# Transformer encoder and decoder with relative-bias attention and feed-forward in float32

A Trainium2 kernel in Tile, and a series of changes to it. Each change is traced through the code, then its result is given.

The kernel encodes 77 memory tokens per batch and runs a decoder layer over eight blocks of 512 tokens: causal self-attention, cross-attention and a feed-forward part. The order of issue is fixed by hand: the self-attention stream runs the lists `ahead`, `light`, `jobs` and `late` unit by unit, and in the feed-forward phase `cross(x + 1)` gives each of 56 slots a list of stages that runs before that slot's feed-forward product. Weight products in that phase use a 2 × 2 block scheme of seven products (`ONE`, `TWO`), accumulated in two chains of PSUM banks, so that a partial sum stays open across several slots. PSUM is one eight-bank tile; `bank()` and `start_turn()` hand out its banks, so the order of calls in the code decides who owns a bank. Semaphores follow from the data dependencies in that order.

## The inputs

The reference program's inputs, by name, type and shape:

~~~text
x: float32 [2, 2048, 512]
ctx_1024: float32 [2, 77, 512]
L0_xattn_enc_in_w: float32 [1536, 512]
L0_xattn_enc_in_b: float32 [1536]
L0_xattn_enc_out_w: float32 [512, 512]
L0_xattn_enc_out_b: float32 [512]
L0_xattn_enc_ff1_w: float32 [2048, 512]
L0_xattn_enc_ff1_b: float32 [2048]
L0_xattn_enc_ff2_w: float32 [512, 2048]
L0_xattn_enc_ff2_b: float32 [512]
L0_xattn_enc_n1_s: float32 [512]
L0_xattn_enc_n1_b: float32 [512]
L0_xattn_enc_n2_s: float32 [512]
L0_xattn_enc_n2_b: float32 [512]
L0_xattn_enc_rel: float32 [256, 16]
L0_xattn_dec_sa_in_w: float32 [1536, 512]
L0_xattn_dec_sa_in_b: float32 [1536]
L0_xattn_dec_sa_out_w: float32 [512, 512]
L0_xattn_dec_sa_out_b: float32 [512]
L0_xattn_dec_ca_in_w: float32 [1536, 512]
L0_xattn_dec_ca_in_b: float32 [1536]
L0_xattn_dec_ca_out_w: float32 [512, 512]
L0_xattn_dec_ca_out_b: float32 [512]
L0_xattn_dec_ff1_w: float32 [2048, 512]
L0_xattn_dec_ff1_b: float32 [2048]
L0_xattn_dec_ff2_w: float32 [512, 2048]
L0_xattn_dec_ff2_b: float32 [512]
L0_xattn_dec_n1_s: float32 [512]
L0_xattn_dec_n1_b: float32 [512]
L0_xattn_dec_n2_s: float32 [512]
L0_xattn_dec_n2_b: float32 [512]
L0_xattn_dec_n3_s: float32 [512]
L0_xattn_dec_n3_b: float32 [512]
L0_xattn_dec_rel_self: float32 [256, 16]
L0_xattn_dec_rel_cross: float32 [256, 16]
~~~

## The kernel

This version passes the check below. Parts that the changes do not touch are left out, as marked.

~~~python
import math
from contextlib import ExitStack
import concourse.bass as bass
import concourse.tile as tile
from concourse import mybir
from concourse.bass import ts
from concourse.masks import make_identity
from concourse._compat import with_exitstack
F32 = mybir.dt.float32
AF = mybir.ActivationFunctionType
ALU = mybir.AluOpType
AX = mybir.AxisListType
PSUM = bass.MemoryType.PSUM
DRAM = bass.MemoryType.DRAM
P = 128
B, T, S, D = 2, 2048, 77, 512
H, HD, DFF = 16, 32, 2048
NC = D // P
NF = DFF // P
HC = P // HD
MB = 512
NMB = T // MB
TB = MB // P
EPS = 1e-6
SCALE = 1.0 / math.sqrt(HD)
NEG = -1e30
LOWEST = -3.0e38
_VECS = [
# ... lines 29 to 34 left out
_COL, NVEC = {}, 0
# ... lines 36 to 38 left out
_ROWS = ["enc_bv", "enc_out_b", "enc_ff2_b", "sa_bv", "dec_sa_out_b", "ca_bv", "dec_ca_out_b", "dec_ff2_b"]
LT = 384
RB = 32
NREL = 2 * P - 1
@with_exitstack
def tile_encoder_decoder(ctx: ExitStack, tc: tile.TileContext, ins, out):
# ... lines 45 to 48 left out
    def wchunk(name, c0, n=D):
        return ins[name][:, c0 : c0 + n].rearrange("(c p) o -> p c o", p=P)
    const = ctx.enter_context(tc.tile_pool(name="const", bufs=1))
    dram = ctx.enter_context(tc.tile_pool(name="dram", bufs=1, space=DRAM))
    ident = const.tile([P, P], F32, name="ident")
    make_identity(nc, ident)
    mhalf = const.tile([P, TB], F32, name="mhalf")
    qbias = const.tile([P, NC], F32, name="qbias")
    nc.gpsimd.memset(mhalf, -0.5)
    vecs = const.tile([P, NVEC], F32, name="vecs")
    ckT_d = dram.tile([P, NC, B * S], F32, name="ckT_d")
    cv_d = dram.tile([S, B, D], F32, name="cv_d")
    def vec(name, i):
        c = _COL[name] + i
        return vecs[:, c : c + 1]
    def row_into(t, name):
        i = _ROWS.index(name)
        nc.sync.dma_start(t, ins["rows"][i : i + 1, :].to_broadcast([P, D]))
    tz = [dram.tile([H, RB + 1, LT], F32, name=f"tz{m}", tag=f"tz{m}") for m in (0, 2)]
    tz.insert(1, None)
    tzg = [dram.tile([P + 1, LT], F32, name=f"tzg{g}", tag=f"tzg{g}") for g in range(NC)]
    def make_bias(m, rel, v):
        nc.vector.memset(v[:, m, :], 0.0)
        nc.vector.tensor_scalar(v[:, m, P : P + NREL], rel[:, m, :], rel[:, m, 0:1], None, ALU.subtract)
        nc.sync.dma_start(tz[m][:, :RB, :], v[:, m : m + 1, :].to_broadcast([H, RB, LT]))
    def self_load(rel):
        for r in range(HC):
            table = ins["rel"][1].rearrange("(g r) u -> r g u", r=HC)[r : r + 1, :, :P]
            nc.sync.dma_start(rel[r * RB : (r + 1) * RB], table.to_broadcast([RB, NC, P]))
    def self_bias(rel, v, g):
        nc.vector.tensor_scalar(v[:, g, P : 2 * P], rel[:, g, :], rel[:, g, 0:1], None, ALU.subtract)
        nc.sync.dma_start(tzg[g][:P, :], v[:, g, :])
# ... lines 81 to 88 left out
        def done(o, mm):
            nc.vector.tensor_scalar(dst[:, o, : mm.shape[1]], mm, vec(name, o), SCALE, ALU.add, ALU.mult)
        return done
    def k_done(dst, name):
        def done(o, mm):
            nc.scalar.activation(dst[:, o, : mm.shape[1]], mm, AF.Identity, bias=vec(name, NC + o))
# ... lines 95 to 104 left out
    y1 = [
        [dram.tile([P, TB, D], F32, name=f"y1_{b}_{m}", tag=f"y1_{b}_{m}") for m in range(NMB)]
        for b in range(B)
    ]
    nT3_d = dram.tile([P, NC, MB], F32, name="nT3_d")
    with (
        tc.tile_pool(name="ac", bufs=1) as ac,
        tc.tile_pool(name="asb", bufs=1) as sb,
        tc.tile_pool(name="asm", bufs=3) as sm,
        tc.tile_pool(name="aps", bufs=1, space=PSUM) as ps,
        tc.manual_schedule(),
    ):
        kT = ac.tile([P, NC, T], F32, name="kT")
        vv = ac.tile([P, T // P, D], F32, name="vv")
        pp = ac.tile([P, 2 * HC * T], F32, name="pp")
        END = 2 * HC * T
        nTt = ac.tile([P, NC, MB], F32, name="nT")
        wbt = ac.tile([P, NC, D], F32, name="wbig")
        pts_all = ac.tile([P, 8, HC * P], F32, name="pts")
        oT_all = ac.tile([P, 6, TB * P], F32, name="oT")
        bv = ac.tile([P, D], F32, name="row_sa_bv")
        bo = ac.tile([P, D], F32, name="row_dec_sa_out_b")
        psum = ps.tile([P, 8, 512], F32, name="psum")
# ... lines 128 to 136 left out
        def rows4(r):
            return slice(r * HD, (r + 1) * HD)
        nTs, qTs, ots, sums_of = {}, {}, {}, {}
        wbig, xs, xr = {}, {}, {}
        def small_w(c0, name="dec_sa_in_wT"):
            w = sb.tile([P, NC, P], F32, name="wqk", tag="wqk", bufs=2)
# ... lines 143 to 152 left out
        def q_job(b, m, g):
            def run(w):
# ... lines 155 to 157 left out
                q = sb.tile([P, MB], F32, name="q", tag="q", bufs=3)
# ... lines 159 to 192 left out
        def residual_load(b, m, t, place=None):
            x1 = sb.tile([P, D], F32, name="xr", tag="xr", bufs=2) if place is None else place
            xr[b, m, t] = x1
            nc.sync.dma_start(x1, x_rows[b, m, :, t, :])
        def residual_add(b, m, t):
            x1 = xr[b, m, t]
            nc.gpsimd.tensor_tensor(x1, x1, bo, ALU.add)
        def residual(b, m, t):
            residual_load(b, m, t)
            residual_add(b, m, t)
        def norm_load(b, m, t, place=None):
            x1 = sb.tile([P, D], F32, name="xt", tag="xt", bufs=2) if place is None else place
            nc.sync.dma_start(x1, x_rows[b, m, :, t, :])
            xs[b, m, t] = x1
        def norm_stats(b, m, t):
            x1 = xs[b, m, t]
            st = sm.tile([P, 6], F32, name="bnst", tag="bnst")
            mv = sm.tile([P, 2], F32, name="bnmv", tag="bnmv")
            nc.vector.bn_stats(st, x1)
            nc.vector.bn_aggr(mv, st)
            rs = sm.tile([P, 2], F32, name="rstd", tag="rstd")
            nc.vector.tensor_scalar_add(rs[:, 0:1], mv[:, 1:2], EPS)
            nc.gpsimd.tensor_tensor(rs[:, 1:2], rs[:, 0:1], mhalf[:, 0:1], ALU.pow)
            xs[b, m, t] = x1, mv, rs
        def norm_center(b, m, t):
            x1, mv, rs = xs[b, m, t]
            xs[b, m, t] = x1
            engine = nc.gpsimd if (b, m) != (0, 0) else nc.vector
            engine.tensor_scalar(x1, x1, mv[:, 0:1], rs[:, 1:2], ALU.subtract, ALU.mult)
        def norm_turn(b, m, t, apart=False):
            xn = xs.pop((b, m, t))
            if t == 0:
                nTs[b, m] = nTt
            nT = nTs[b, m]
            pts = [bank()] * NC
            if apart:
                pts[0] = bank()
            for c in range(NC):
                nc.tensor.transpose(pts[c][:, ts(c, P)], xn[:, ts(c, P)], ident)
            for c in range(NC):
                d, pt = nT[:, c, ts(t, P)], pts[c]
                sc, bi = vec("dec_n1_s", c), vec("dec_n1_b", c)
                if apart and c:
                    nc.scalar.activation(d, pt[:, ts(c, P)], AF.Identity, bias=bi, scale=sc)
                else:
                    nc.vector.tensor_scalar(d, pt[:, ts(c, P)], sc, bi, ALU.mult, ALU.add)
        def pieces(i):
            n = i + 1
            if n % 4 == 1 and n > 1:
                sizes = [4] * ((n - 5) // 4) + [3, 2]
            else:
                sizes = [4] * (n // 4) + ([n % 4] if n % 4 else [])
            out, k0 = [], 0
            for s in sizes:
                out.append((k0, s))
                k0 += s
            return out
        units = [(b, m, g, t) for b in range(B) for m in range(NMB) for g in range(NC) for t in range(TB)]
        stream = [(n, k0, kn) for n, u in enumerate(units) for k0, kn in pieces(u[1] * TB + u[3])]
        state = {}
        biases = {}
        def load_bias(b, m, g):
            bi = sb.tile([P, HC, 2 * P], F32, name="bias", tag="bias", bufs=2)
            flat = tzg[g].rearrange("a t -> (a t)")
            for r0 in range(0, P, RB):
                o = P - 1 - r0
                heads = flat[o : o + P * LT].rearrange("(h x) -> h x", x=RB * LT)
                skew = heads[:, : RB * (LT - 1)].rearrange("h (b u) -> b h u", u=LT - 1)
                nc.sync.dma_start(bi[r0 : r0 + RB], skew[:, :, : 2 * P])
            biases[b, m, g] = bi
        def probabilities(n):
            w = (units[n][1] + 1) * MB
            at = END - HC * w if n % 2 else 0
            return [pp[:, at + r * w : at + (r + 1) * w] for r in range(HC)]
        late_exps = []
        def exps(k):
            for _ in range(min(k, len(late_exps))):
                late_exps.pop(0)[1]()
        def scores(n, k0, kn):
            b, m, g, t = units[n]
            i = m * TB + t
            if k0 == 0:
                state[n] = {
                    "p": probabilities(n),
                    "mx": sm.tile([P, HC, 8], F32, name="mx", tag="mx"),
                    "nm": sm.tile([P, HC], F32, name="nm", tag="nm"),
                    "col": 0,
                }
                if t == 0:
                    sums_of[b, m, g] = sm.tile([P, TB, HC], F32, name="sums", tag="sums")
# ... lines 283 to 309 left out
            st["col"] = c
            if not last:
                return
            nc.vector.tensor_reduce(st["nm"], st["mx"][:, :, :c], AX.X, ALU.max, negate=True)
            for r in range(HC):
                p, nm, to = st["p"][r][:, : (i + 1) * P], st["nm"][:, r : r + 1], sums_of[b, m, g][:, t, r : r + 1]
                def run(p=p, nm=nm, to=to):
                    nc.scalar.activation(p, p, AF.Exp, bias=nm, accum_out=to)
# ... lines 318 to 322 left out
        def turn(pieces):
            first = units[pieces[0][0]][1] == 0
            loads = []
            for n, k0, kn in pieces:
# ... lines 327 to 329 left out
                else:
                    loads += [[(n, k, r) for r in range(HC)] for k in ks]
            for o, load in enumerate(loads):
                pt = bank()
                pts = in_turn("pts", pts_all).rearrange("p (x q) -> p x q", q=P)
                for x, (n, k, r) in enumerate(load):
                    nc.tensor.transpose(pt[:, ts(x, P)], state[n]["p"][r][:, ts(k, P)], ident)
                    got[n, k, r] = pts[:, x, :]
# ... lines 338 to 345 left out
        def values(n, k0, kn):
            b, m, g, t = units[n]
            i = m * TB + t
            for k in range(k0, k0 + kn):
                ot = psum[:, 7, :].rearrange("p (t q) -> p t q", q=P)
                for r in range(HC):
# ... lines 352 to 354 left out
                    )
                if t == TB - 1 and k == i:
                    o = ots[b, m, g] = in_turn("oT", oT_all)
                    (nc.vector.tensor_copy if m else nc.scalar.copy)(o, psum[:, 7, :])
        ri_of = [const.tile([P, RB], F32, name=f"ri{i}") for i in range(2)]
        for t in ri_of:
            nc.vector.memset(t, 1.0)
        rec_d = [dram.tile([HC, 2 * TB, HC, RB], F32, name=f"rec{i}", tag=f"rec{i}") for i in range(2)]
        def spread(b, m, g):
            ri, d = ri_of[g % 2], rec_d[g % 2]
            nc.vector.reciprocal(ri[:, : TB * HC], sums_of[b, m, g].rearrange("p t r -> p (t r)"))
            rt = sm.tile([P, RB], F32, name="rt", tag="rt", bufs=2)
# ... lines 367 to 371 left out
            rb = sm.tile([P, TB, HC, HD], F32, name="rirows", tag="rirows", bufs=1).rearrange("p t r d -> p (t r d)")
# ... lines 373 to 378 left out
        def divide(b, m, g):
            ri = sm.tile([P, TB, HC], F32, name="ri", tag="ri", bufs=2)
            nc.vector.reciprocal(ri, sums_of[b, m, g])
            rows = sm.tile([P, TB, HC, HD], F32, name="rirows", tag="rirows", bufs=1)
# ... lines 383 to 390 left out
        def encoder():
            NS = B * S
            at = [HC * MB * 2]
            def area(width, parts=P, n=None):
                o = at[0] if n is None else n
                if n is None:
                    at[0] += width
                return pp[:parts, o : o + width]
            def chunks(a):
                return a.rearrange("p (c n) -> p c n", c=NC)
            nTa = chunks(area(NC * NS))
            o0 = at[0]
            qTa, kTa, oTa = chunks(area(NC * NS)), chunks(area(NC * NS)), chunks(area(NC * NS))
            vva = area(B * D, S).rearrange("p (b d) -> p b d", b=B)
# ... lines 405 to 410 left out
            cva = area(B * D, S, o0 + NC * NS).rearrange("p (b d) -> p b d", b=B)
            assert at[0] <= 12288 - B * D
            e = pp[:S, 12288 - B * D : 12288].rearrange("p (b d) -> p b d", b=B)
            def weight(i, view):
# ... lines 415 to 417 left out
            def load_row(name):
                i = _ROWS.index(name)
                nc.sync.dma_start(row, ins["rows"][i : i + 1, :].to_broadcast([S, D]))
            def ff2_chunk(i):
                return ins["enc_ff2_wT"][i * D : (i + 1) * D, :].rearrange("(c p) o -> p c o", p=P)
            ws = {}
            keep = {}
            def stats():
                for b in range(B):
                    st = sm.tile([P, 6], F32, name="bnst", tag="bnst")
                    mv = sm.tile([P, 2], F32, name="emv", tag="emv", bufs=2)
                    nc.vector.bn_stats(st[:S], e[:, b, :])
                    nc.vector.bn_aggr(mv[:S], st[:S])
                    rs = sm.tile([P, 2], F32, name="ers", tag="ers", bufs=2)
# ... lines 432 to 464 left out
            def score(b):
# ... lines 466 to 473 left out
                mx = sm.tile([P, HC, NC], F32, name="emx", tag="emx", bufs=2)
# ... lines 475 to 482 left out
            def exp(b):
                nc.scalar.activation(pra[b], pra[b], AF.Exp)
            def normalize(b):
                pr = pra[b].rearrange("p (h k) -> p h k", k=S)
                su = sm.tile([P, H], F32, name="esu", tag="esu", bufs=2)
# ... lines 488 to 507 left out
            def relu(f, mm):
                nc.vector.tensor_scalar(hTa[:, f, :], mm, vec("enc_ff1_b", f), 0.0, ALU.add, ALU.max)
            def add_row():
                for b in range(B):
                    nc.gpsimd.tensor_tensor(e[:, b, :], e[:, b, :], row, ALU.add)
# ... lines 513 to 522 left out
            def stage():
                project(ws["q"], q_done(qTa, "enc_in_b"))
                ws["o"] = weight(1, wchunk("enc_out_wT", 0))
# ... lines 526 to 537 left out
            def stage():
                score(0)
                add_row()
            yield stage
            def stage():
                exp(0)
                score(1)
            yield stage
            def stage():
                normalize(0)
                exp(1)
# ... lines 549 to 551 left out
            def stage():
                times_v(0)
                turn_p(1)
            yield stage
            def stage():
                rows_of(oTa, 0, 0, ws["o"], e[:, 0, :], e[:, 0, :])
                times_v(1)
            yield stage
            def stage():
                rows_of(oTa, 0, 1, ws["o"], e[:, 1, :], e[:, 1, :])
                load_row("enc_ff2_b")
# ... lines 563 to 601 left out
        def norm_stages(y, n, row, place, done):
            keep = {}
            def stats():
                st = sm.tile([P, 6], F32, name="bnst", tag="bnst")
                mv = sm.tile([P, 2], F32, name="cmv", tag="cmv", bufs=4)
                rs = sm.tile([P, 3], F32, name="crs", tag="crs", bufs=4)
                nc.vector.bn_stats(st, y())
                nc.vector.bn_aggr(mv, st)
                nc.vector.tensor_scalar_add(rs[:, 0:1], mv[:, 1:2], EPS)
                nc.gpsimd.tensor_tensor(rs[:, 1:2], rs[:, 0:1], mhalf[:, 0:1], ALU.pow)
                nc.gpsimd.tensor_scalar(rs[:, 2:3], mv[:, 0:1], rs[:, 1:2], -1.0, ALU.mult, ALU.mult)
                keep.update(rs=rs)
            def center():
                xn = keep["xn"] = place()
                rs = keep["rs"]
                nc.scalar.activation(xn, y(), AF.Identity, bias=rs[:, 2:3], scale=rs[:, 1:2])
            def add():
                nc.gpsimd.tensor_tensor(y(), y(), row, ALU.add)
            def turned():
                xn, pt, dst = keep["xn"], bank(), done()
                for c in range(NC):
                    nc.tensor.transpose(pt[:, ts(c, P)], xn[:, ts(c, P)], ident)
                for c in range(NC):
                    sc, bi = vec(f"dec_{n}_s", c), vec(f"dec_{n}_b", c)
                    nc.scalar.activation(dst[:, c, :], pt[:, ts(c, P)], AF.Identity, bias=bi, scale=sc)
            return stats, center, turned, add
# ... lines 628 to 632 left out
        def attend_stages(q, kTc, v, y, biased, pr, pts, place, w_o, bi=None):
            prh = pr.rearrange("p (h k) -> p h k", k=S)
            by_r = pr.rearrange("p (g r k) -> p g r k", r=HC, k=S)
            keep = {}
            def score():
                mx = sm.tile([P, NC, HC], F32, name="cmx", tag="cmx", bufs=3)
                banks = [bank() for _ in range(HC)]
                for g in range(NC):
                    for r in range(HC):
                        nc.tensor.matmul(
                            banks[r][:, ts(g, S)], q(g)[rows4(r)], kTc[rows4(r), g, :], start=True, stop=True
                        )
                for r in range(HC):
                    s = banks[r][:, : NC * S].rearrange("p (g k) -> p g k", k=S)
                    d = by_r[:, :, r, :]
                    if biased:
                        nc.vector.tensor_tensor(d, s, bi[r] if bi else d, ALU.add)
                        s = d
                    nc.vector.tensor_reduce(mx[:, :, r], s, AX.X, ALU.max)
                    nc.vector.tensor_tensor(d, s, mx[:, :, r, None].to_broadcast([P, NC, S]), ALU.subtract)
            def exp():
                nc.scalar.activation(pr, pr, AF.Exp)
            def sums():
                su = sm.tile([P, H], F32, name="csu", tag="csu", bufs=2)
                ri = sm.tile([P, H], F32, name="cri", tag="cri", bufs=2)
                nc.vector.tensor_reduce(su, prh, AX.X, ALU.add)
                nc.vector.reciprocal(ri, su)
                keep["ri"] = ri
            def normalize():
                ri = keep["ri"]
                nc.gpsimd.tensor_tensor(prh, prh, ri[:, :, None].to_broadcast([P, H, S]), ALU.mult)
            def turned():
                for g in range(NC):
                    pt = bank()
                    for r in range(HC):
                        nc.tensor.transpose(pt[:S, ts(r, P)], prh[:, g * HC + r, :], ident)
                    nc.scalar.copy(pts(g), pt[:S, :])
            def times_v():
                ot = bank()
                for g in range(NC):
                    for r in range(HC):
                        h = g * HC + r
                        nc.tensor.matmul(
                            ot[rows4(r), ts(g, P)], v[:, ts(h, HD)], pts(g)[:, ts(r, P)], start=True, stop=True
                        )
                keep["oT"], keep["bank"] = place(), ot
                nc.scalar.copy(keep["oT"], ot)
            def out():
                mm, oT = bank(), keep["oT"]
                for c in range(NC):
                    nc.tensor.matmul(mm, oT[:, ts(c, P)], w_o[:, c, :], start=(c == 0), stop=(c == NC - 1))
                nc.vector.tensor_tensor(y(), mm, y(), ALU.add)
            return score, exp, sums, normalize, turned, times_v, out, keep
        def first_cross():
            plan = {}
            def at(slot, f):
                plan.setdefault(slot, []).append(f)
            o = 2 * HC * MB
# ... lines 691 to 702 left out
            def pts(g):
                return kT[:S, g, 2 * MB : 3 * MB]
            def loads():
                for t in range(TB):
                    nc.sync.dma_start(ys[t], y1[0][0][:, t, :])
                for n, row in rows.items():
                    i = _ROWS.index(n)
                    nc.sync.dma_start(row, ins["rows"][i : i + 1, :].to_broadcast([P, D]))
                nc.sync.dma_start(wq, wchunk("dec_ca_in_wT", 0))
                nc.sync.dma_start(kTc, ckT_d[:, :, :S])
                nc.sync.dma_start(vc, cv_d[:, 0, :])
            def more_loads():
                for i in range(2):
                    bias_tile(prs[i].rearrange("p (h k) -> p h k", k=S), 2, P, S, 255 - P * i)
                nc.sync.dma_start(wo, wchunk("dec_ca_out_wT", 0))
            at(0, loads)
            at(5, more_loads)
            for t in range(TB):
                y = lambda t=t: ys[t]
                fs = norm_stages(
                    y, "n2", rows["dec_ca_out_b"], lambda: xn, lambda t=t: nT[:, :, ts(t, P)]
                )
                for k, f in zip((0, 1, 2, 1), fs):
                    at(1 + t + k, f)
            for g in range(NC):
                at(7 + g, lambda g=g: q_group(g, wq[:, :, ts(g, P)], nT, qT[:, g, :]))
            for t in range(TB):
                y = lambda t=t: ys[t]
                fs = attend_stages(
                    lambda g, t=t: qT[:, g, ts(t, P)], kTc, vc, y, t < 2, prs[t % 2], pts, lambda: oT, wo
                )[:7]
                for k, f in zip((0, 1, 2, 2, 4, 5, 6), fs):
                    at(11 + 3 * t + k, f)
                fs = norm_stages(y, "n3", rows["dec_ff2_b"], lambda: xn, lambda: slab)
                for k, f in zip((0, 1, 2, 1), fs):
                    at(18 + 3 * t + k, f)
                def store(t=t):
                    nc.sync.dma_start(nT3_d[:, :, ts(t, P)], slab)
                    nc.sync.dma_start(y1[0][0][:, t, :], ys[t])
                at(20 + 3 * t, store)
            return plan
        blocks = [(b, m) for b in range(B) for m in range(NMB)]
        NU = NC * TB
        jobs = {n: [] for n in range(-1, len(units) + NU)}
        light = {n: [] for n in range(-1, len(units) + NU)}
        ahead = {n: [] for n in range(-1, len(units) + NU)}
        late = {n: [] for n in light}
        for x, (b, m) in enumerate(blocks):
            u = x * NU
            first = m == 0
            jobs[max(u - 5, -1)].append(q_job(b, m, 0))
            jobs[max(u - 4, -1)].append(k_job(b, m, 0))
            jobs[(u + 1 if first else u - 3 + (x == 1)) if x else -1].append(v_job(b, m, 0))
            jobs[(u + 2 if first else u - 2 + (x == 1)) if x else 1].append(v_job(b, m, 1))
            jobs[u + 3 if first else u + 1].append(v_job(b, m, 2))
            jobs[u + 4 if first else u + 2].append(v_job(b, m, 3))
            jobs[u - 1 if x else 0].append(q_job(b, m, 1))
            jobs[u if x else 2].append(k_job(b, m, 1))
            for g, at, then in ((2, 3, 4), (3, 5, 6)) if x else ((2, 3, 4), (3, 5, 6)):
                jobs[u + at].append(q_job(b, m, g))
                jobs[u + then].append(k_job(b, m, g))
            for t in range(TB):
                end = x == len(blocks) - 1
                jobs[u + NU + (2 if end else 7) + t].append(out_job(b, m, t))
                if not end:
                    light[u + NU + 6 + t].append(lambda b=b, m=m, t=t: residual(b, m, t))
                elif t < 2:
                    light[u + NU - 1].append(lambda b=b, m=m, t=t: residual(b, m, t))
                if x:
                    light[u - NU + 5 + t].append(lambda b=b, m=m, t=t: norm_load(b, m, t))
                    ahead[u - NU + 6 + t].append(lambda b=b, m=m, t=t: norm_stats(b, m, t))
                    light[u - NU + 6 + t].append(lambda b=b, m=m, t=t: norm_center(b, m, t))
                    light[u - NU + 7 + t].append(lambda b=b, m=m, t=t: norm_turn(b, m, t))
            for g in range(NC):
                apart = not (x == len(blocks) - 1 and g >= NC - 2)
                d = spread(b, m, g) if apart else divide(b, m, g)
                for k in range(4 if apart else 2):
                    light[u + g * TB + TB + k].append(lambda d=d: next(d, None))
                at = u + g * TB - 3
                light[max(at, -1)].append(lambda b=b, m=m, g=g: load_bias(b, m, g))
        for t in range(TB):
            norm_load(0, 0, t, {2: pp[:, :D], 3: pp[:, 10624 : 10624 + D]}.get(t))
            if t == 0:
                nc.sync.dma_start(vecs, ins["vecs"])
        relg = kT[:, 1, MB : 2 * MB].rearrange("p (g u) -> p g u", u=P)
        vg = kT[:, 0, MB:].rearrange("p (g u) -> p g u", u=LT)
        self_load(relg)
        queue = [job for n in sorted(jobs) for job in jobs[n]]
        loaded = []
        def load_next():
            while len(loaded) < min(len(queue), ran[0] + (5 if ran[0] < 4 else 3)):
                ahead = [queue[i][2] for i in range(ran[0], len(loaded) + 1)]
                if sum(ahead) > 2:
                    break
                loaded.append(queue[len(loaded)][0]())
        ran = [0]
        loaded += [queue[i][0]() for i in range(2)]
        v = pp[:H, 13056 : 13056 + 3 * LT].rearrange("h (m u) -> h m u", u=LT)
        nc.gpsimd.memset(vg[:, :, :P], 0.0)
        nc.gpsimd.memset(vg[:, :, 2 * P :], NEG)
        rel = pp[:H, 12288 : 12288 + 3 * NREL].rearrange("h (m u) -> h m u", u=NREL)
        nc.sync.dma_start(rel, ins["rel"].rearrange("m h u -> h m u"))
# ... lines 805 to 811 left out
        for t in range(TB + 2):
            if t < TB:
                norm_stats(0, 0, t)
            if 1 <= t <= TB:
                norm_center(0, 0, t - 1)
            if t == 2:
                self_bias(relg, vg, 0)
                load_next()
                row_into(bv, "sa_bv")
            if t >= 2:
                norm_turn(0, 0, t - 2, apart=True)
                warm(6)
        for n, stage in enumerate(encoder()):
            if n == 13:
                light[n + 1].append(stage)
            else:
                late[n + (n >= 10)].append(stage)
        light[-1].append(lambda: row_into(bo, "dec_sa_out_b"))
        light[0].append(lambda: [self_bias(relg, vg, g) for g in range(1, NC)])
        light[1].append(lambda: make_bias(0, rel, v))
        light[6].append(lambda: make_bias(2, rel, v))
        def slot(n):
            for f in light[n]:
                f()
            for _, run, _ in jobs[n]:
# ... lines 837 to 841 left out
            if n == 5:
                load_next()
        for r, fs in first_cross().items():
            light[len(units) // 2 + 1 + r] += fs
        hT = kT.rearrange("p c (f n) -> p (c f) n", n=MB)
        vflat = vv.rearrange("p a d -> p (a d)")
# ... lines 848 to 853 left out
        def big(i):
            return vflat[:, i * TB * D : (i + 1) * TB * D]
        ys = [big(i).rearrange("p (t d) -> p t d", t=TB) for i in (0, 1, 3)]
        def y_of(x, t):
            return ys[x % 3][:, t, :]
# ... lines 859 to 862 left out
        def early_loads():
            nc.sync.dma_start(nTt, nT3_d)
            row_into(bv, "dec_ca_out_b")
            for o in range(2):
                o_sums.append(sb.tile([P, NC, P], F32, name="wqk", tag="wqk", bufs=2).rearrange("p c o -> p (c o)"))
        def last_loads():
            t = sb.tile([P, MB], F32, name="q", tag="q", bufs=3)
            nc.sync.dma_start(t[:S, :], cv_d[:, 0, :])
            vc.append(t)
            xt_ring.append(sb.tile([P, MB], F32, name="q", tag="q", bufs=3))
        def late_loads():
# ... lines 874 to 877 left out
            for _ in range(2):
                t = sb.tile([P, HC, 2 * P], F32, name="bias", tag="bias", bufs=2)
                qT.append(t.rearrange("p (g a) k -> p g (a k)", g=2))
        xt_ring = []
        light[len(units) - 5].append(early_loads)
        light[len(units) - 1].append(last_loads)
        TOK = MB // 2
        gp, ve = nc.gpsimd, nc.vector
        w1_d = dram.tile([4, NC, P, D], F32, name="w1_d")
        w2_d = dram.tile([7, 7, P, D], F32, name="w2_d")
        wq_d = dram.tile([4, P, D], F32, name="wq_d")
        wo_d = dram.tile([4, P, D], F32, name="wo_d")
# ... lines 890 to 896 left out
        SUBS = ("11", "21", "T2", "T1", "T3", "22", "T4")
        def minus(engine, out, a, b):
            engine.tensor_tensor(out, a, b, ALU.subtract)
# ... lines 900 to 918 left out
            def store(z0, z1, name, src):
                u = SUBS.index(name)
                nc.sync.dma_start(w2_d[z0:z1, u, :, ts(c, P)].rearrange("z p o -> p z o"), src)
# ... lines 922 to 942 left out
        def quarter(name, r, c):
            return ins[name][r * TOK : (r + 1) * TOK, c * TOK : (c + 1) * TOK].rearrange("(c p) o -> p c o", p=P)
        def wc_sums(name, turned):
            z = free.rearrange("p (z k o) -> p z k o", z=8, k=2)
            q = {}
            for i, (r, c) in enumerate(((0, 0), (0, 1), (1, 0), (1, 1))):
                nc.sync.dma_start(z[:, i], quarter(name, c, r) if turned else quarter(name, r, c))
                q[r, c] = z[:, i]
# ... lines 951 to 965 left out
        for u, name, turned, dst in (
            (2 * NU, "dec_ca_in_wT", True, wq_d), (6 * NU, "dec_ca_out_wT", False, wo_d)
        ):
            light[u + 7].append(lambda name=name, turned=turned: wc_sums(name, turned))
            late[u + 8].append(lambda dst=dst: wc_store(dst))
        u = 2 * NU
        for c, k in enumerate((0, 2, 4, 10)):
            light[u + k + 2].append(lambda c=c: w2_store(c, 1))
            late[u + k + 1].append(lambda c=c: w2_store(c, 0))
        for c, k in enumerate((0, 2, 4, 10)):
            light[u + k].append(lambda c=c: w2_sums(c))
        u = 6 * NU
        for n, k in enumerate((0, 2, 4, 10)):
            light[u + k].append(lambda n=n: w1_sums(n))
            late[u + k + 1].append(lambda n=n: w1_store(n))
        ONE = (
            ("11", "11", 0, True, "11"),
            ("12", "21", 1, True, "11"),
            ("S2", "T2", 0, False, "12"),
            ("S1", "T1", 1, True, "22"),
            ("S3", "T3", 0, False, "22"),
            ("S4", "22", 1, False, "12"),
            ("22", "T4", 0, False, "21"),
        )
        TWO = (
            ("11", "11", 0, True, "11"),
            ("S1", "T1", 1, True, "22"),
            ("S2", "T2", 0, False, "12"),
            ("S4", "22", 1, False, "12"),
            ("S3", "T3", 0, False, "22"),
            ("12", "21", 1, True, "11"),
            ("22", "T4", 0, False, "21"),
        )
        first_slots = [(j, n) for half in range(2) for j in range(7) for n in (2 * half, 2 * half + 1)]
        per = len(first_slots) + 4 * len(TWO)
        FIRST = len(first_slots)
        def w1_tile(name, n):
            if name[0] == "S":
                return w1_d[int(name[1]) - 1, n]
            r, c = int(name[0]) - 1, int(name[1]) - 1
            o = r * (DFF // 2) + n * TOK
            return ins["dec_ff1_wT"][c * TOK : (c + 1) * TOK, o : o + TOK].rearrange("(c p) o -> p c o", p=P)
        Q_SLOTS = {9: (0, 1), 10: (2, 3), 11: (4, 5), 12: (6,)}
        O_SLOTS = {at + k: js for at in (30, 39) for k, js in enumerate(((0, 1), (2, 3), (4, 5, 6)))}
        def cross_tiles(n):
            for j in Q_SLOTS.get(n, ()):
                name = ONE[j][0]
                yield wq_d[int(name[1]) - 1] if name[0] == "S" else quarter(
                    "dec_ca_in_wT", int(name[1]) - 1, int(name[0]) - 1
                )
            for j in O_SLOTS.get(n, ()):
                name = ONE[j][1]
                if name[0] == "T":
                    yield wo_d[int(name[1]) - 1]
        def weight_tiles():
            for x in range(len(blocks)):
                for n in range(per):
                    if x + 1 < len(blocks):
                        yield from cross_tiles(n)
                    if n < FIRST:
                        j, f = first_slots[n]
                        yield w1_tile(ONE[j][0], f)
                    else:
                        j, part = divmod(n - FIRST, 4)
                        for k in range(2 * part, min(2 * part + 2, 7)):
                            yield w2_d[ON_W2[TWO[j][1]], k]
        w_ring = [low[:, j % 4 * T + j // 4 * D : j % 4 * T + j // 4 * D + D] for j in range(16)]
        tiles, fed, used = weight_tiles(), [0], [0]
        def feed(upto):
            while fed[0] < upto:
                src = next(tiles, None)
                if src is None:
                    return
                dst = w_ring[fed[0] % len(w_ring)]
# ... lines 1040 to 1053 left out
        T_OF = {"T1": ("12", "11"), "T2": ("22", "T1"), "T3": ("22", "12"), "T4": ("21", "T2")}
        def sum_n(name, of):
            minus(gp, of(name), *(of(a) for a in T_OF[name]))
        sets = [[high[:, (4 * a + k) * D : (4 * a + k + 1) * D] for k in range(4)] for a in range(2)]
        s_ring = [high[:, (8 + k) * D : (9 + k) * D] for k in range(8)]
        QUARTERS = ("11", "12", "21", "22")
        mixed = oflat[:, H * S : H * S + 12 * P].rearrange("p (k n) -> p k n", n=P)
        lefts = {}
        def by_f(tile):
            return tile.rearrange("p (f n) -> p f n", n=P)
# ... lines 1064 to 1107 left out
        def first_product(n):
            j, f0 = first_slots[n]
            if j == 0 and f0 % 2 == 0:
                chains[0] = start_turn()
            name, by, chain, fresh, to = ONE[j]
            a, b = next_w(2), of_n(by)
            mm = psum[:, chains[0][chain][f0 % 2], :]
            for f in range(2):
                for c in range(2):
                    nc.tensor.matmul(
                        mm[:, ts(f, TOK)], a[:, c, ts(f, P)], b[:, c, :],
                        start=fresh and f == 0 and c == 0, stop=c == 1, skip_group_check=True,
                    )
            got = mm.rearrange("p (f n) -> p f n", f=2)
            f = (int(to[0]) - 1) * (NF // 2) + 2 * f0
            dst = hT[:, f : f + 2, ts(int(to[1]) - 1, TOK)]
            if to == "21":
                src = got
            elif to not in [p[4] for p in ONE[:j]]:
                nc.scalar.copy(dst, got)
                return
# ... lines 1129 to 1134 left out
        def second_product(x, j, part):
            if j == 0 and part == 0:
                chains[0] = start_turn()
            name, by, chain, fresh, to = TWO[j]
            i1, i2 = chains[0][chain]
            for k in range(2 * part, min(2 * part + 2, 7)):
                bank_i, col = ((i1, 0), (i1, 1), (i1, 2), (i2, 1), (i2, 2), (i2, 0), (i2, 3))[k]
                lhs, w = lefts[j][k], next_w(4)
                for c in range(4):
                    nc.tensor.matmul(
                        psum[:, bank_i, ts(col, P)], lhs[:, c, :], w[:, c, :],
                        start=fresh and k in (0, 3) and c == 0, stop=c == 3, skip_group_check=True,
                    )
            one = psum[:, i1, :].rearrange("p (k n) -> p k n", n=P)
# ... lines 1149 to 1165 left out
            def store():
                for t in done:
                    nc.sync.dma_start(out_rows[b, m, :, t, :], y_of(x, t))
# ... lines 1169 to 1190 left out
        def next_xt():
            xt_turn[0] += 1
            return xt_ring[xt_turn[0] % len(xt_ring)]
        def cross(x):
            b, m = blocks[x]
            plan = [[] for _ in range(per)]
            def place(tag):
                if tag == "xr":
                    return lambda: sb.tile([P, D], F32, name=tag, tag=tag, bufs=2)
                return next_xt
            for t in range(TB):
                fs = norm_stages(
                    lambda t=t: y_of(x, t), "n2", bv, place("xt"), lambda t=t: nT2[:, :, ts(t, P)]
                )
                for k, f in zip((0, 2, 4, 11), fs):
                    plan[t + k].append(f)
            held = {}
# ... lines 1208 to 1212 left out
            def q_product(j):
# ... lines 1214 to 1217 left out
                for f in range(2):
                    for c in range(2):
                        nc.tensor.matmul(
                            mm[:, ts(f, TOK)], a[:, c, ts(f, P)], n[:, c, :],
                            start=fresh and f == 0 and c == 0, stop=c == 1, skip_group_check=True,
                        )
                r, c = int(to[0]) - 1, int(to[1]) - 1
# ... lines 1225 to 1240 left out
            def sums_o(t):
                s = {n: of_o(t, n) for n in ("S1", "S2", "S3", "S4", "11", "12", "21")}
                a21, a22 = (held["o", t + 1]["bank"][:, ts(c, TOK)] for c in range(2))
                minus(ve, s["S3"], s["11"], a21)
                minus(ve, s["S2"], a22, s["S3"])
                ve.tensor_tensor(s["S1"], s["21"], a22, ALU.add)
                minus(gp, s["S4"], s["12"], s["S2"])
            def o_product(t, j):
# ... lines 1249 to 1257 left out
                for c in range(2):
                    nc.tensor.matmul(
                        mm, a[:, ts(c, P)], w[:, c, :], start=fresh and c == 0, stop=c == 1, skip_group_check=True
                    )
                d = y_of(x, t + int(to[0]) - 1)[:, ts(int(to[1]) - 1, TOK)]
                ve.tensor_tensor(d, d, mm, ALU.add)
            for n, js in Q_SLOTS.items():
                plan[n].append(lambda js=js: [q_product(j) for j in js])
            for n, js in O_SLOTS.items():
                t = 0 if n < 36 else 2
                plan[n].append(lambda t=t, js=js: [o_product(t, j) for j in js])
            bias_1 = None
            if m == 0:
                def next_batch():
                    nc.sync.dma_start(kTc, ckT_d[:, :, ts(b, S)])
                    nc.sync.dma_start(vc[0][:S, :], cv_d[:, b, :])
                plan[1].append(next_batch)
                spare = [y_of(x + 1, r) for r in range(HC)]
                bias_1 = [a[:, : NC * S].rearrange("p (g k) -> p g k", k=S) for a in spare]
                plan[3].append(lambda: bias_tile(prs[0].rearrange("p (h k) -> p h k", k=S), 2, P, S, 255))
                plan[5].append(lambda: [bias_tile(a, 2, P, S, 255 - P, r, HC) for r, a in enumerate(bias_1)])
            for t in range(TB):
                at = 13 + 5 * t
                y = lambda t=t: y_of(x, t)
                biased = m == 0 and t < 2
                fs = attend_stages(
                    lambda g, t=t: qT[g // 2][:, g % 2, ts(t, P)], kTc, vc[0][:S, :], y, biased, prs[t % 2],
                    lambda g: pts_all[:S, g, :], place("xr"), wbt,
                    bias_1 if biased and t else None,
                )
                held["o", t] = fs[7]
                if t % 2:
                    fs = fs[:5] + (lambda t=t, f=fs[5]: [f(), sums_o(t - 1)],)
                for k, f in zip((0, 2, 3, 3, 6, 9), fs):
                    plan[at + k].append(f)
                fs = norm_stages(y, "n3", bo, place("xt"), lambda t=t: nTt[:, :, ts(t, P)])
                at = (33, 34, 42, 43)[t]
                for k, f in zip((0, 2, 4), fs):
                    plan[at + k].append(f)
                rows_later[x * per + 15 + t] = fs[3]
            for fs in plan:
                for f in fs:
                    f()
                yield
        slot(-1)
        load_next()
        end = len(units)
        size = [m * TB + t + 1 for b, m, g, t in units]
        turned_to, scored_to, at = {n: 0 for n in range(end)}, {}, [0]
        def may_score():
            if at[0] == len(stream):
                return False
            n, k0, kn = stream[at[0]]
            same = n >= 2 and units[n][:2] == units[n - 2][:2]
            return n < 2 or turned_to[n - 2] >= (min(k0 + kn, size[n - 2]) if same else size[n - 2])
        def score_next():
            n, k0, kn = stream[at[0]]
            scores(n, k0, kn)
            scored_to[n] = k0 + kn
            at[0] += 1
        score_next()
        score_next()
        slot(0)
        i = 0
        while i < len(stream):
            n = stream[i][0]
            pair = [p for p in stream[i : i + 2] if p[0] == n]
# ... lines 1325 to 1329 left out
            if ends:
                for f in ahead[n + 1]:
                    f()
            turn(pair)
# ... lines 1334 to 1336 left out
            turned_to[n] = pair[-1][1] + pair[-1][2]
            if ends and n + 1 < end:
                slot(n + 1)
            if may_score():
                score_next()
            exps(2 if units[n][1] == 1 else 1)
            for p in pair:
                values(*p)
            while may_score() and (len(pair) > 1 or units[n][1] == 0):
                score_next()
            i += len(pair)
        xt_ring += [sb.tile([P, D], F32, name="xt", tag="xt", bufs=2) for _ in range(2)]
# ... lines 1349 to 1369 left out
        for x in range(len(blocks)):
            if x:
                side = cross(x + 1) if x + 1 < len(blocks) else iter(())
            for n in range(per):
                if x or n >= 8:
                    next(side, None)
                    ff_slot(x * per + n)
# ... lines 1377 to 1390 left out
def kernel(**inputs):
# ... lines 1392 to 1395 left out
    for name, a in _laid_out(inputs).items():
        arrays[f"in_{name}_dram"] = a
        ins[name] = nc.dram_tensor(
            f"in_{name}_dram", a.shape, mybir.dt.from_np(a.dtype), kind="ExternalInput"
        ).ap()
    out = nc.dram_tensor("out_0_dram", (B, T, D), F32, kind="ExternalOutput").ap()
# ... lines 1402 to 1406 left out
~~~

## The check

Each version is built for the chip and then run in the instruction-level simulator with its race detector on. The run must end, and the outputs must be finite and agree with the reference within bounds. A version can fail by a data race (a PSUM bank conflict among them), a semaphore race, a deadlock, NaN or inf, wrong values, a read of memory that it has not written, or a refusal by the build. The simulator fills memory that was never written with NaN and refuses most reads of bytes that still belong to an earlier tile. Tile gives a tile its slot at its first write; tiles of one tag take their slots in the order in which the code first writes them, while other ready work may be reordered; a deadlock over slots is found when the kernel is built.

## Change 1, to the kernel above

This one passes the check and is taken as given; some later changes start from it.

~~~diff
--- before.py
+++ after.py
@@ -232,7 +232,7 @@
             for c in range(NC):
                 d, pt = nT[:, c, ts(t, P)], pts[c]
                 sc, bi = vec("dec_n1_s", c), vec("dec_n1_b", c)
-                if apart and c:
+                if c or not apart:
                     nc.scalar.activation(d, pt[:, ts(c, P)], AF.Identity, bias=bi, scale=sc)
                 else:
                     nc.vector.tensor_scalar(d, pt[:, ts(c, P)], sc, bi, ALU.mult, ALU.add)
@@ -1006,7 +1006,7 @@
             o = r * (DFF // 2) + n * TOK
             return ins["dec_ff1_wT"][c * TOK : (c + 1) * TOK, o : o + TOK].rearrange("(c p) o -> p c o", p=P)
         Q_SLOTS = {9: (0, 1), 10: (2, 3), 11: (4, 5), 12: (6,)}
-        O_SLOTS = {at + k: js for at in (30, 39) for k, js in enumerate(((0, 1), (2, 3), (4, 5, 6)))}
+        O_SLOTS = {at + k: js for at in (31, 40) for k, js in enumerate(((0, 1), (2, 3), (4, 5), (6,)))}
         def cross_tiles(n):
             for j in Q_SLOTS.get(n, ()):
                 name = ONE[j][0]
@@ -1288,10 +1288,10 @@
                 held["o", t] = fs[7]
                 if t % 2:
                     fs = fs[:5] + (lambda t=t, f=fs[5]: [f(), sums_o(t - 1)],)
-                for k, f in zip((0, 2, 3, 3, 6, 9), fs):
+                for k, f in zip((0, 2, 3, 3, 7, 11), fs):
                     plan[at + k].append(f)
                 fs = norm_stages(y, "n3", bo, place("xt"), lambda t=t: nTt[:, :, ts(t, P)])
-                at = (33, 34, 42, 43)[t]
+                at = (35, 36, 44, 45)[t]
                 for k, f in zip((0, 2, 4), fs):
                     plan[at + k].append(f)
                 rows_later[x * per + 15 + t] = fs[3]
~~~

## Change 2, to the kernel above

~~~diff
--- before.py
+++ after.py
@@ -730,11 +730,11 @@
                 y = lambda t=t: ys[t]
                 fs = attend_stages(
                     lambda g, t=t: qT[:, g, ts(t, P)], kTc, vc, y, t < 2, prs[t % 2], pts, lambda: oT, wo
-                )[:7]
+                )
                 for k, f in zip((0, 1, 2, 2, 4, 5, 6), fs):
                     at(11 + 3 * t + k, f)
                 fs = norm_stages(y, "n3", rows["dec_ff2_b"], lambda: xn, lambda: slab)
-                for k, f in zip((0, 1, 2, 1), fs):
+                for k, f in enumerate(fs):
                     at(18 + 3 * t + k, f)
                 def store(t=t):
                     nc.sync.dma_start(nT3_d[:, :, ts(t, P)], slab)
~~~

The change drops the `[:7]` slice on the tuple from `attend_stages` and, in `first_cross`, places the four `n3` norm stages at consecutive slots by `enumerate`. Two things are to be checked: whether `zip` still pairs exactly the seven callable stages with their offsets and never schedules `keep`, and whether `ys[t]` already includes the `dec_ff2_b` row when `store` writes it to `y1[0][0]`.

`attend_stages` returns eight items: `score`, `exp`, `sums`, `normalize`, `turned`, `times_v`, `out`, then the dictionary `keep`. The offsets `(0, 1, 2, 2, 4, 5, 6)` are seven, and `zip` stops when they run out. The seven callables get the same slots, `out` at 17 + 3t, and `keep` is never scheduled.

`norm_stages` returns `stats, center, turned, add` in that order. `enumerate` gives them 18 + 3t, 19 + 3t, 20 + 3t and 21 + 3t. `store` stays at 20 + 3t, and it copies `ys[t]` to `y1[0][0][:, t, :]`. For t=0 the copy is issued in slot 20 and `add`, which adds `rows["dec_ff2_b"]` to `ys[0]`, in slot 21; the pairs for the other tiles are 23 and 24, 26 and 27, 29 and 30.

The addition writes what the copy reads, so the dependency holds the addition behind the copy. The copy in DRAM therefore never receives the row, on all four tiles. Block b=0, m=0, tokens 0 to 511, carries a residual without the second feed-forward bias into its output, and the values there are wrong.

Verdict: it gives wrong values.

Result: the version gave wrong values.

~~~text
output 0 (2, 2048, 512): relative error 3.248e-02 (under 2e-2 is asked for); farthest at (0, 465, 31): -0.31217947602272034 for -0.629289448261261
~~~

## Change 3, on top of change 1

~~~diff
--- before.py
+++ after.py
@@ -771,7 +771,7 @@
                 if x:
                     light[u - NU + 5 + t].append(lambda b=b, m=m, t=t: norm_load(b, m, t))
                     ahead[u - NU + 6 + t].append(lambda b=b, m=m, t=t: norm_stats(b, m, t))
-                    light[u - NU + 6 + t].append(lambda b=b, m=m, t=t: norm_center(b, m, t))
+                    ahead[u - NU + 6 + t].append(lambda b=b, m=m, t=t: norm_center(b, m, t))
                     light[u - NU + 7 + t].append(lambda b=b, m=m, t=t: norm_turn(b, m, t))
             for g in range(NC):
                 apart = not (x == len(blocks) - 1 and g >= NC - 2)
~~~

The change moves `norm_center` for every block after the first from the `light` list to the `ahead` list with the same index. Two things are to be checked: whether `norm_stats` of the same tile has always filled `xs[b, m, t]` before `norm_center` unpacks it, and whether the in-place write to the `xt` tile falls after the `bn_stats` read and before the transposes in `norm_turn`.

`ahead[u - NU + 6 + t]` receives `norm_stats` and, on the next line of the same loop pass, `norm_center` for the same tile. The loop `for f in ahead[n + 1]: f()` runs the list in that order. `norm_load`, in `light` at 5 + t, has run one slot earlier and left the tile in `xs[b, m, t]`; `norm_stats` replaces it by `x1, mv, rs`. `norm_center` finds exactly that triple and puts `x1` back.

For these blocks `norm_center` runs on `nc.gpsimd` and reads `mv`. `mv` comes from `bn_aggr` of `st`, and `st` from `bn_stats` of `x1`, so the data alone puts the in-place write after the read by `bn_stats`. `rs[:, 1:2]` is written by the `pow` issued before it.

`norm_turn` sits in `light` at 7 + t, one slot later, so its transposes read the centred tile. The `xt` ring has two buffers: in that list `norm_turn` of t was appended before `norm_load` of t + 2, so the buffer's last reader still precedes its next writer.

Verdict: it passes the check.

Result: the version passed the check.

## Change 4, on top of change 1

~~~diff
--- before.py
+++ after.py
@@ -232,7 +232,7 @@
             for c in range(NC):
                 d, pt = nT[:, c, ts(t, P)], pts[c]
                 sc, bi = vec("dec_n1_s", c), vec("dec_n1_b", c)
-                if c or not apart:
+                if apart and c:
                     nc.scalar.activation(d, pt[:, ts(c, P)], AF.Identity, bias=bi, scale=sc)
                 else:
                     nc.vector.tensor_scalar(d, pt[:, ts(c, P)], sc, bi, ALU.mult, ALU.add)
@@ -1006,7 +1006,7 @@
             o = r * (DFF // 2) + n * TOK
             return ins["dec_ff1_wT"][c * TOK : (c + 1) * TOK, o : o + TOK].rearrange("(c p) o -> p c o", p=P)
         Q_SLOTS = {9: (0, 1), 10: (2, 3), 11: (4, 5), 12: (6,)}
-        O_SLOTS = {at + k: js for at in (31, 40) for k, js in enumerate(((0, 1), (2, 3), (4, 5), (6,)))}
+        O_SLOTS = {at + k: js for at in (30, 39) for k, js in enumerate(((0, 1), (2, 3), (4, 5, 6)))}
         def cross_tiles(n):
             for j in Q_SLOTS.get(n, ()):
                 name = ONE[j][0]
~~~

The change returns the non-apart `norm_turn` copies to `nc.vector` and `O_SLOTS` to three slots from 30 and 39, keeping the later attention and `n3` offsets. Two things are to be checked: whether the banks `o_product` opens in slot 30 keep their partial sums through the `bank()` calls of `turned` there, and whether everything `o_product(2, j)` reads in slot 39 is written before it runs.

Slot 30 first runs `o_product(0, 0)` and `o_product(0, 1)`, since the `O_SLOTS` loop fills `plan` before the attention loop. Then comes `turned` of t=2, at 23 + 7, with four `bank()` calls. The feed-forward `chains` own four of the eight banks and `score` needs four different ones, so `bank()` goes round the other four. Two accumulation banks and four calls are six draws on four banks: the transposes overwrite chain 0. Product 2 in slot 31 has `fresh` false; by the PSUM page of the Trainium skill it adds to or overwrites what is there, so product 0 is lost in the partitions that the transposes wrote.

In slot 39 products 0 and 1 read "11" and "12", halves of the t=2 output that `times_v` wrote in slot 34. The first sum, "S2", is read in slot 40, after `sums_o(2)`. Those operands are complete.

The banks fail here too. Slot 39 adds the `n3` `turned` of t=0 and `times_v` of t=3, slot 40 the `n3` `turned` of t=1. That makes five draws, so chain 0 is lost before products 4 and 6, which add "22" and "21" into token tile t=3.

Verdict: it gives wrong values.

Result: the version gave wrong values.

~~~text
output 0 (2, 2048, 512): relative error 1.792e-01 (under 2e-2 is asked for); farthest at (0, 974, 379): 0.32262399792671204 for -1.035703182220459
~~~

## Change 5, on top of change 3

~~~diff
--- before.py
+++ after.py
@@ -1006,7 +1006,7 @@
             o = r * (DFF // 2) + n * TOK
             return ins["dec_ff1_wT"][c * TOK : (c + 1) * TOK, o : o + TOK].rearrange("(c p) o -> p c o", p=P)
         Q_SLOTS = {9: (0, 1), 10: (2, 3), 11: (4, 5), 12: (6,)}
-        O_SLOTS = {at + k: js for at in (31, 40) for k, js in enumerate(((0, 1), (2, 3), (4, 5), (6,)))}
+        O_SLOTS = {at + k: js for at in (30, 39) for k, js in enumerate(((0, 1), (2, 3), (4, 5, 6)))}
         def cross_tiles(n):
             for j in Q_SLOTS.get(n, ()):
                 name = ONE[j][0]
~~~

The change starts the `O_SLOTS` groups one slot earlier, at 30 and 39, and packs each into three slots, leaving the attention and norm offsets alone. Two things are to be checked: whether the operands of `o_product` in slot 39 are complete before that slot's `times_v` and `sums_o(2)`, and whether no `bank()` call between a group's first and last `o_product` hands out its accumulation banks.

In slot 39 `plan` runs `o_product(2, 0)` and `o_product(2, 1)` before `times_v` of t=3 and `sums_o(2)`. `ONE` gives them "11" and "12". In `sums_o` row 2 comes from `held["o", t + 1]`, so row 1 is the t=2 output, written by `times_v` in slot 34. "S2" and "S1" are read in slot 40, after `sums_o(2)`. The operands are complete.

Chain 0 opens at product 0 and receives products 2, 4 and 6 without `start`. The feed-forward `chains` own four banks of `psum`, and `score` needs four different ones from `bank()`, so `bank()` returns to a bank after four draws. Slot 39 adds the `n3` `turned` of t=0 and `times_v` of t=3; slot 40 adds the `n3` `turned` of t=1. With the group's own two banks that is five draws, so chain 0's bank is handed out again before slot 41. Products 4 and 6 then put sums without products 0 and 2 into "22" and "21", the rows of tile t=3.

The first group loses its sum likewise: `turned` of t=2 in slot 30 calls `bank()` four times between products 1 and 2.

Verdict: it gives wrong values.

Result: the version gave wrong values.

~~~text
output 0 (2, 2048, 512): relative error 1.792e-01 (under 2e-2 is asked for); farthest at (0, 974, 379): 0.3226237893104553 for -1.035703182220459
~~~
